# Transformer block: layer norms, multi-head attention, top-2 routed expert feed-forward

A Trainium2 kernel in raw Bass, and a series of changes to it. Each change is traced through the code, then its result is given.

The kernel runs in two phases: attention over the batches, then a feed-forward phase of shared and routed expert steps. Each engine has its own instruction stream, and counted semaphores alone order one stream against another. In the attention phase each pass of `body` works on several batches at once, with layer norm ahead of projection, projection ahead of scores, and output behind them, and the PSUM banks `misc` pass between these stages. In the feed-forward phase weights are split into high parts by ScalarE (`cut_high`) and low parts by GpSimd (`cut_low`), in two halves chosen by parity. GpSimd also scatters normalised rows from the four quarters of `rows` to expert chunks and later gathers the results, while the sync queue loads inputs and stores outputs.

## The inputs

The reference program's inputs, by name, type and shape:

~~~text
L0_attn_x: float32 [16, 512, 256]
L0_attn_Wq: float32 [256, 256]
L0_attn_bq: float32 [256]
L0_attn_Wk: float32 [256, 256]
L0_attn_bk: float32 [256]
L0_attn_Wv: float32 [256, 256]
L0_attn_bv: float32 [256]
L0_attn_gamma: float32 [256]
L0_attn_beta: float32 [256]
L0_ffn_router_w: float32 [8, 256]
L0_ffn_experts_bias: float32 [8]
L0_ffn_w1: float32 [8, 256, 512]
L0_ffn_w3: float32 [8, 256, 512]
L0_ffn_w2: float32 [8, 512, 256]
L0_ffn_sw1: float32 [1, 256, 512]
L0_ffn_sw3: float32 [1, 256, 512]
L0_ffn_sw2: float32 [1, 512, 256]
~~~

## The kernel

This version passes the check below. Parts that the changes do not touch are left out, as marked.

~~~python
from contextlib import ExitStack
import concourse.bass as bass
from concourse import mybir
ALU = mybir.AluOpType
ACT = mybir.ActivationFunctionType
AX_X = mybir.AxisListType.X
F32 = mybir.dt.float32
R32 = mybir.dt.float32r
BF16 = mybir.dt.bfloat16
U32 = mybir.dt.uint32
I32 = mybir.dt.int32
P = 128
HIGH_BITS = 0xFFFFF000
MASKED = -float(2**32)
LN1_EPS, LN2_EPS = 1e-5, 1e-8
PART_PAIRS = [(0, 0), (1, 0), (0, 1), (1, 1), (0, 2), (2, 0)]
def await_(engine, sem, count):
    if not isinstance(count, int) or count > 0:
        engine.wait_ge(sem, count)
def chain(engine, sem, per_batch):
    at = [0, 0]
    def begin(batch):
        at[:] = [batch, 0]
    def mark(ins):
        at[1] += 1
        ins.then_inc(sem, 1)
    def link(ins):
        mark(ins)
        engine.wait_ge(sem, at[0] * per_batch + at[1])
    def end():
        assert at[1] == per_batch, tuple(at)
    return begin, mark, link, end
def attention_phase(nc, t, part_dram, xn_dram, rows_dram, top, place):
    B, S, C = t["x"].shape
    H = 16
    D = C // H
    NT = S // P
    NC = C // P
    HT = H // NC
    E = t["rw"].shape[0]
    NPAIR = len(PART_PAIRS)
    ROW_MASK = NPAIR * D
    ROWS_S = ROW_MASK + 1
    ROWS_ST = ROWS_S + 2
    GROUPS, GH = H // 4, 4
    HH = H // 2
    part_scr = nc.dram_tensor("part_scr", (2, 3, NC, P, S), BF16, kind="Internal").ap()
    mask_scr = nc.dram_tensor("mask_scr", (2, S), BF16, kind="Internal").ap()
    neg_scr = nc.dram_tensor("neg_scr", (2, 2 * HH, S), BF16, kind="Internal").ap()
    with ExitStack() as ctx:
        def sb(name, shape, dt=F32):
            return ctx.enter_context(nc.sbuf_tensor(name, shape, dt))
        def ps(name, shape, dt=F32):
            return ctx.enter_context(nc.psum_tensor(name, shape, dt))
        def sem(name):
            return ctx.enter_context(nc.semaphore(name))
# ... lines 57 to 114 left out
        AUG_DMAS = 2 * NPAIR + 2
# ... lines 116 to 126 left out
        NU = len(s_units)
# ... lines 128 to 133 left out
        NPV = GROUPS * NT
        K_BANK, V_BANK, O_BANK = (1, 0, 0, 1), (0, 1, 1, 0), (0, 0, 1, 0)
        K_AT = (9, 11, 15, 17)
        S0, V1, R0, Q1, T1, D1, R1, SH, SL, REM, T2, T3, ROOT, RD, NRD, DH, DL, SUM, MEAN = (
            2, 1, 0, 3, 4, 5, 6, 7, 8, 9, 10, 11, 12, 13, 14, 15, 16, 17, 18)
        TILE_ORDER = [t_ + NC * w for t_ in range(NC) for w in range(2)]
        def unit_view(bank, heads, width):
            return bank[:, 0:heads * width].rearrange("p (h k) -> p h k", h=heads)
        def iterations(engine, body):
            def static(i):
                body(i, i % 2, 1 <= i <= B, 0 <= i < B, 0 <= i + 1 < B, 0 <= i + 2 < B, 0 <= i + 3 < B)
# ... lines 145 to 158 left out
            def load_x(b):
                sp.dma_start(x_sb[:], t["x"][b].rearrange("(t p) c -> p t c", p=P)).then_inc(x_in, 16)
# ... lines 161 to 180 left out
            def store_masks(b):
                await_(sp, mk_out, b + 1)
                sp.dma_start(mask_scr.rearrange("w (t p) -> (w t) p", p=P), mkT[:]).then_inc(mk_stored, 16)
# ... lines 184 to 201 left out
            def body(i, par, tail, attend, maxima, project, norm):
                if maxima:
                    await_(sp, st_scored, NU * i)
                    await_(sp, qk_written[1], 16 * 2 * (i + 2))
                    load_aug(i + 1, 1 - par, 1)
                if attend:
                    load_neg(i, par, 1)
                if project:
                    store_norm(i + 2)
                if norm and (not isinstance(i, int) or i + 4 < B):
                    await_(sp, a_ready, i + 4)
                    load_x(i + 4)
                if project:
                    store_parts(i + 2, 0)
                    await_(sp, qk_written[0], 16 * 2 * (i + 3))
                    store_masks(i + 2)
                if tail:
                    await_(sp, y_done, i)
                    sp.dma_start(part_dram[i - 1].rearrange("(t p) c -> p t c", p=P), y[:]).then_inc(y_stored, 16)
                if attend:
                    await_(sp, a2_ready, i)
                    await_(sp, xn_stored, 16 * (i + 1))
                    sp.dma_start(osum[:], xn_dram[i].rearrange("(t p) c -> p t c", p=P)).then_inc(res_in, 16)
                    sp.dma_start(res[:], t["x"][i].rearrange("(t p) c -> p t c", p=P)).then_inc(res_in, 16)
                if project:
                    if attend:
                        await_(sp, st_scored, NU * i + NU2)
                    load_aug(i + 2, par, 0)
                    store_parts(i + 2, 1)
                if maxima:
                    load_neg(i + 1, 1 - par, 0)
# ... lines 233 to 237 left out
        def _(pool):
# ... lines 239 to 277 left out
            def body(i, par, tail, attend, maxima, project, norm):
                if tail:
                    await_(pool, res_in, 32 * i)
                    for q in range(NT):
                        gp.tensor_tensor(res[:, q], res[:, q], beta_b[:], ALU.add).then_inc(res_ready, 1)
                    await_(pool, o_normed, GROUPS * i)
                    gp.tensor_tensor(osum[:], osum[:], y[:], ALU.add).then_inc(osum_ready, 1)
                if project:
                    second(i + 2, 0)
                    second(i + 2, 1)
                    third(i + 2, 0)
                if tail:
                    await_(pool, v2_ready, i)
                    gp.tensor_tensor(sm2[:, 3], sm2[:, 2], half[:], ALU.pow).then_inc(s2_ready, 1)
                if project:
                    third(i + 2, 1)
                if norm:
                    await_(pool, v1_ready, i + 4)
                    gp.tensor_tensor(sm[:, 2], sm[:, 1], half[:], ALU.pow).then_inc(s1_ready, 1)
                if project:
                    second(i + 2, 2)
                if tail:
                    await_(pool, y_scaled, i)
                    await_(pool, res_ready, NT * i)
                    gp.tensor_tensor(y[:], y[:], res[:], ALU.add).then_inc(y_done, 1)
                if project:
                    second(i + 2, 3)
                    third(i + 2, 2)
                    third(i + 2, 3)
                if norm:
                    quotient(i + 3)
            iterations(pool, body)
        @block.scalar
        def _(act):
            fn = nc.scalar.activation
            def exps(b, u):
                g, j, h, heads = st_units[u]
                w = S - P * j
                await_(act, st_scored, NU * b + u + 1)
                if u == first_unit[g, j]:
                    await_(act, pv_done, NPV * b + NT * g + j - 1)
                fn(pT[:, j % 2, h:h + heads, 0:w], unit_view(st_ps[u % 2], heads, w), ACT.Exp).then_inc(exp_done, 1)
            def copy_out(b, g):
                await_(act, pv_done, NPV * b + NT * (g + 1))
                await_(act, o_ps, GROUPS * b + g - 1)
                fn(oTs[:, g % 2], oT[g % 2][:], ACT.Copy).then_inc(ot_copied, 1)
            def copy_neg(b, tt):
                await_(act, neg_ps[tt], b + 1)
                await_(act, neg_stored[tt], 16 * b)
                fn(negT[:, tt], misc[1][0:2 * HH, 0:S // 2].bitcast(BF16), ACT.Copy).then_inc(neg_out[tt], 1)
            def x_high(b, c):
                await_(act, xt_ps, NC * b + c + 1)
                fn(xhl[:, 0, c], misc[1 - c][:], ACT.Copy).then_inc(xh_done, 1)
            def tile_out(b, k):
                u = TILE_ORDER[k]
                await_(act, qk_ps, 2 * NC * b + k + 1)
                if k == 0:
                    await_(act, b2_done, 2 * NC * b)
                await_(act, qk_written[k // 2], 32 * b)
                scale = float(D) ** -0.5 if u < NC else 1.0
                fn(parts[:, 0, u], misc[K_BANK[k]][:], ACT.Relu, bias=bcol[:, u:u + 1], scale=scale)
                fn(qf[:, u], misc[K_BANK[k]][:], ACT.Relu, bias=bcol[:, u:u + 1], scale=scale).then_inc(qf_ready, 1)
            await_(act, bcol_ok, 1)
            def body(i, par, tail, attend, maxima, project, norm):
                for s in range(NU):
                    if attend:
                        exps(i, s)
                    if s == 2 and tail:
                        copy_out(i - 1, 3)
                    if s == 3 and attend:
                        copy_neg(i, 1)
                    if s == 4 and maxima:
                        await_(act, v_out, NT * (i + 2))
                        await_(act, pv_done, NPV * i)
                        fn(v_aug[1 - par][:, :, :, 0:D], vtmp[:].rearrange("p t (h d) -> p t h d", h=H),
                           ACT.Relu).then_inc(vaug_done, 1)
                    if s in (5, 7) and project:
                        x_high(i + 2, (s - 5) // 2)
                    if s in K_AT and project:
                        tile_out(i + 2, K_AT.index(s))
                    if s == 12 and tail:
                        await_(act, a2_ready, i)
                        for q in range(NT):
                            last = fn(junk[:, q], y[:, q], ACT.Square, accum_out=vs[:, q:q + 1])
                        last.then_inc(vs_done, 1)
                    if s == 14 and attend:
                        copy_out(i, 0)
                    if s == 13 and project:
                        await_(act, mk_ps, i + 3)
                        await_(act, mk_stored, 16 * (i + 2))
                        fn(mkT[:], misc[1][0:2 * NT, 0:P // 2].bitcast(BF16), ACT.Copy).then_inc(mk_out, 1)
                    if s == 24 and attend:
                        copy_out(i, 1)
                    if s == 23 and maxima:
                        copy_neg(i + 1, 0)
                    if s == 8 and norm:
                        await_(act, a_ready, i + 4)
                        fn(ln_t[:], ln_a[:], ACT.Square).then_inc(sq_done, 1)
                    if s == 35 and attend:
                        copy_out(i, 2)
            iterations(act, body)
        @block.vector
        def _(dve):
# ... lines 381 to 402 left out
            setup(vec.tensor_tensor(wv[1][:, :, 0:C], wst[:, 2], wv[0][:, :, 0:C].bitcast(F32), ALU.subtract))
            await_(dve, rows_in, 16 * 7)
            for a in range(2):
                vec.tensor_copy(browp[:, C * a:C * (a + 1)].rearrange("o (t d h) -> o t d h", t=NC, h=HT),
# ... lines 407 to 414 left out
            vec.tensor_scalar(bcol[:, 0:NC], misc[1][:, 0:NC], float(D) ** -0.5, None, ALU.mult)
            vec.tensor_copy(bcol[:, NC:2 * NC], misc[1][:, NC:2 * NC]).then_inc(bcol_ok, 1)
            ln_begin, ln_mark, ln, ln_end = chain(dve, chain_ln, 40)
            neg_begin, _, neg, neg_end = chain(dve, chain_neg, 2)
# ... lines 419 to 434 left out
            def ln_mean_fold(b):
                fold(lanes[:], sm[:, SUM], ln)
# ... lines 437 to 445 left out
            def ln_var_fold(b):
                fold4(lanes[:, :, 0:4], lanes[:, :, 4:8], sm[:, SUM], ln)
                vec.tensor_scalar(sm[:, V1], sm[:, SUM], 1.0 / C, LN1_EPS, ALU.mult, ALU.add).then_inc(v1_ready, 1)
# ... lines 449 to 475 left out
            def ln_quotient_bits(b):
                vec.tensor_scalar(ln_q[:].bitcast(U32), ln_q[:].bitcast(U32), HIGH_BITS, None, ALU.bitwise_and
                                  ).then_inc(q_ready, 1)
            def ln_masks(b):
                await_(dve, normed, b + 1)
                ln(vec.tensor_reduce(lanes[:], xn[:].rearrange("p t (k l) -> p t l k", l=16), AX_X, ALU.add))
            def ln_masks_end(b):
# ... lines 483 to 486 left out
                ln_mark(vec.tensor_scalar(mk[:, 0], msk[:], 1.0, None, ALU.mult))
                vec.tensor_scalar(mk[:, 1], msk[:], 1.0, -MASKED, ALU.subtract, ALU.mult).then_inc(xn_ready, 1)
            def x_low(b, c):
                await_(dve, xh_done, NC * b + c + 1)
                vec.tensor_tensor(xhl[:, 1, c], misc[1 - c][:], xhl[:, 0, c].bitcast(F32), ALU.subtract
                                  ).then_inc(xl_done, 1)
            def second_part(b, k):
                await_(dve, r1_done, 2 * NC * b + k + 1)
                u = TILE_ORDER[k]
                vec.tensor_copy(parts[:, 1, u], r1[:, u]).then_inc(b1_done, 1)
            def values_out(b, q):
# ... lines 498 to 502 left out
                vec.tensor_tensor(vtmp[:, q], bank[:, 0:C], bv_b[:], ALU.add)
                vec.tensor_tensor(lg[:, q], bank[:, C:C + E], rbias_b[:], ALU.add).then_inc(v_out, 1)
            def find_top(b):
                dve.wait_ge(v_out, NT * (b + 1))
                vec.memset(place8[:], 0)
                for i in range(NT):
# ... lines 509 to 515 left out
                dve.wait_ge(top_chain, 3 * b + 2)
                vec.tensor_scalar(place[:, b], place8[:, :, 0:2], 1.0, None, ALU.mult).then_inc(top_chain, 1)
            def row_maximum(b, u):
                q, h, heads, keys = s_units[u]
# ... lines 520 to 529 left out
            def normalise(b, g):
                await_(dve, o_ps, GROUPS * b + g + 1)
                await_(dve, o_normed, GROUPS * b + g)
                om = misc[O_BANK[g]][:].rearrange("p (t h e) -> p t h e", t=NT, h=GH)
                vec.reciprocal(rsum[:], om[:, :, :, D]).then_inc(chain_norm, 1)
                await_(dve, chain_norm, 2 * (GROUPS * b + g) + 1)
                vec.tensor_tensor(rsum[:], rsum[:], mq[:, b].rearrange("p (t o) -> p t o", o=1).to_broadcast(
                    [P, NT, GH]), ALU.mult).then_inc(chain_norm, 1)
                await_(dve, chain_norm, 2 * (GROUPS * b + g) + 2)
                yg = y[:, :, GH * D * g:GH * D * (g + 1)].rearrange("p t (h d) -> p t h d", h=GH)
                vec.tensor_tensor(yg, om[:, :, :, 0:D], rsum[:].rearrange("p t (h o) -> p t h o", o=1).to_broadcast(
                    [P, NT, GH, D]), ALU.mult).then_inc(o_normed, 1)
            s2 = [sm2[:, k] for k in range(9)]
            def out_centre(b):
# ... lines 544 to 562 left out
            def out_gamma(b):
                for i in range(NT):
                    last = vec.scalar_tensor_tensor(y[:, i], y[:, i], sm2[:, 8, i:i + 1], gamma_b[:], ALU.mult, ALU.mult)
                last.then_inc(y_scaled, 1)
            def body(i, par, tail, attend, maxima, project, norm):
                for s in range(NU):
                    if maxima:
# ... lines 570 to 632 left out
        def _(pe):
            mm, tp = nc.tensor.matmul, nc.tensor.transpose
            await_(pe, consts_dve, 1)
            await_(pe, rows_in, 16 * 7)
            for c in range(NC):
                last = tp(misc[0][:, E * c:E * (c + 1)], rw_sb[:, P * c:P * (c + 1)], identf[0:E, 0:E])
# ... lines 639 to 644 left out
            await_(pe, bcol_ok, 1)
            def three(out, lhs, rhs, first, last):
                for n, (a, c) in enumerate(((0, 0), (0, 1), (1, 0))):
                    ins = mm(out, lhs[a], rhs[c], start=first and n == 0, stop=last and n == 2)
                return ins
            def transposes(b, c):
                for i in range(NT):
                    last = tp(misc[1 - c][:, P * i:P * (i + 1)], xn[:, i, P * c:P * (c + 1)], identf[:])
                last.then_inc(xt_ps, 1)
            def project_tile(b, k):
                u = TILE_ORDER[k]
                for c in range(NC):
                    last = three(misc[K_BANK[k]][:], [w[:, c, u] for w in wqk], [xhl[:, a, c] for a in range(2)],
                                 c == 0, c == NC - 1)
                last.then_inc(qk_ps, 1)
            def values(b, q):
                for c in range(NC):
                    last = three(misc[V_BANK[q]][:, 0:C + E], [xhl[:, a, c, P * q:P * (q + 1)] for a in range(2)],
                                 [w[:, c] for w in wv], c == 0, c == NC - 1)
                last.then_inc(v_ps, 1)
            def mask_rows(b):
                tp(misc[1][0:2 * NT, 0:P // 2].bitcast(BF16), mk[:].rearrange("p a t -> p (a t)"), identb[:]
                   ).then_inc(mk_ps, 1)
            def row_scores(b, par, u):
                if u % NU2 == 0:
                    await_(pe, aug_loaded[u // NU2], 16 * AUG_DMAS * (b + 1))
                await_(pe, s_max, 2 * NU * b + 2 * (u - 1))
                q, h0, heads, keys = s_units[u]
                v = unit_view(s_ps[u % 2], heads, keys)
                for n in range(heads):
                    mm(v[:, n], q_aug[par][0:ROWS_S, h0 + n, P * q:P * (q + 1)], k_aug[par][0:ROWS_S, h0 + n, 0:keys],
                       start=True, stop=False)
                    last = mm(v[:, n, keys - P:keys], identb[:], cmask[:, 0], start=False, stop=True)
                last.then_inc(s_scored, 1)
            def maxima_rows(b, tt):
                await_(pe, nm_ready[tt], b + 1)
                for q in range(NT):
                    last = tp(misc[1][0:2 * HH, (P // 2) * q:(P // 2) * (q + 1)].bitcast(BF16),
                              nm[:, tt, q].rearrange("p a h -> p (a h)"), identb[:])
                last.then_inc(neg_ps[tt], 1)
# ... lines 685 to 696 left out
            def weigh(b, par, g, j):
# ... lines 698 to 700 left out
                if j == 0:
                    await_(pe, ot_copied, GROUPS * b + g - 1)
                for n in range(GH):
                    last = mm(oT[g % 2][32 * n:32 * (n + 1), P * j:S], v_aug[par][:, j, GH * g + n],
# ... lines 705 to 707 left out
            def output_rows(b, g):
                await_(pe, ot_copied, GROUPS * b + g + 1)
                for i in range(NT):
                    last = tp(misc[O_BANK[g]][:, P * i:P * (i + 1)], oTs[:, g % 2, P * i:P * (i + 1)], identf[:])
                last.then_inc(o_ps, 1)
            def body(i, par, tail, attend, maxima, project, norm):
                for s in range(NU):
                    b = i + 2
                    if s == 3 and attend:
                        if tail:
                            await_(pe, o_normed, GROUPS * i - 1)
                        else:
                            await_(pe, v_out, NT * (i + 2) - 1)
                        maxima_rows(i, 1)
                    if s == 4 and tail:
                        await_(pe, v_out, NT * (min(i + 2, B) if isinstance(i, int) else i + 2))
                        await_(pe, o_normed, GROUPS * i - 2)
                        output_rows(i - 1, 3)
                    if project:
                        if s == 5:
                            await_(pe, xn_ready, b + 1)
                            await_(pe, neg_out[1], i + 1)
                            await_(pe, v_out, NT * b)
                            transposes(b, 0)
                        if s == 7:
                            await_(pe, o_normed, GROUPS * i)
                            transposes(b, 1)
                        if s == K_AT[0]:
                            await_(pe, xl_done, NC * (b + 1))
                            project_tile(b, 0)
                        if s == K_AT[1]:
                            project_tile(b, 1)
                        if s == 13:
                            await_(pe, qf_ready, 2 * NC * b + 1)
                            mask_rows(b)
                        if s == K_AT[2]:
                            await_(pe, qf_ready, 2 * NC * b + 2)
                            project_tile(b, 2)
                        if s == K_AT[3]:
                            await_(pe, mk_out, b + 1)
                            project_tile(b, 3)
                    if s == 22 and attend:
                        if project:
                            await_(pe, qf_ready, 2 * NC * b + 3)
                        await_(pe, o_normed, GROUPS * i)
                        output_rows(i, 0)
                    if s == 23 and maxima:
                        if project:
                            await_(pe, qf_ready, 2 * NC * b + 4)
                        await_(pe, neg_out[1], i + 1)
                        maxima_rows(i + 1, 0)
                    if project:
                        if s == 25:
                            await_(pe, qf_ready, 2 * NC * b + 3)
                            await_(pe, o_normed, GROUPS * i + 1)
                            values(b, 0)
                        if s == 27:
                            await_(pe, qf_ready, 2 * NC * b + 4)
                            await_(pe, neg_out[0], i + 2)
                            values(b, 1)
                    if s == 28 and attend:
                        if project:
                            await_(pe, v_out, NT * b + 1)
                        await_(pe, o_normed, GROUPS * i + 1)
                        output_rows(i, 1)
                    if project:
                        if s == 30:
                            await_(pe, v_out, NT * b + 2)
                            values(b, 2)
                        if s == 32:
                            await_(pe, v_out, NT * b + 1)
                            await_(pe, o_normed, GROUPS * i + 2)
                            values(b, 3)
                    if s == 39 and attend:
                        if project:
                            await_(pe, v_out, NT * b + 3)
                        if maxima:
                            await_(pe, neg_out[0], i + 2)
                        await_(pe, neg_out[1], i + 1)
                        output_rows(i, 2)
                    if maxima:
                        row_scores(i + 1, 1 - par, s)
# ... lines 790 to 798 left out
def routed_chunks(tokens, experts, size):
    return (2 * tokens + experts * (size - 1)) // size
def ffn_phase(nc, t, part_dram, xn_dram, rows_dram, top, place, out):
    B, S, C = t["x"].shape
    E, _, HID = t["w1"].shape
    NT, NC, NH = S // P, C // P, HID // P
    TILES = B * NT
    CHUNKS = routed_chunks(B * S, E, S)
    HALF = B // 2
    FIRST_R, FIRST_B, STEPS = HALF, HALF + CHUNKS, 2 * HALF + CHUNKS
    assert CHUNKS % 2 == 1 and HALF % 2 == 0 and HALF >= 6 and S & (S - 1) == 0
    PIECES = 6
    results_dram = nc.dram_tensor("expert_results", (CHUNKS * S, C), F32, kind="Internal").ap()
    row_list = rows_dram.rearrange("b k r c -> (b k r) c")
    with ExitStack() as ctx:
        def sb(name, shape, dt=F32):
            return ctx.enter_context(nc.sbuf_tensor(name, shape, dt))
        def ps(name, shape, dt=F32):
            return ctx.enter_context(nc.psum_tensor(name, shape, dt))
        def sem(name):
            return ctx.enter_context(nc.semaphore("f_" + name))
# ... lines 820 to 856 left out
        N_CONSTS = 5 + E
        def known(v):
            return isinstance(v, int)
        def piece(q, par):
            if q < 4:
                a, c = q // 2, q % 2
                return w_up[par][0][:, a, c], w_up[par][1][:, a, c], w_raw[:, a, HID * c:HID * (c + 1)]
            m = NH // 2 * (q - 4)
            raw = w_raw[:, 2, C * m:C * (m + NH // 2)].rearrange("p (m n) -> p m n", n=C)
            return w_dn[par][0][:, m:m + NH // 2], w_dn[par][1][:, m:m + NH // 2], raw
        def first_half(engine, step):
            for c in range(4):
                step(c, c % 2, c)
            with engine.Fori(2, HALF // 2 - 1) as pair:
                for par in range(2):
                    step(pair * 2 + par, par, pair * 2 + par)
            for c in range(HALF - 2, HALF):
                step(c, c % 2, c)
        def routed(engine, step):
            for r in range(2):
                step(FIRST_R + r, r, r)
            with engine.Fori(1, CHUNKS // 2) as pair:
                for par in range(2):
                    r = pair * 2 + par
                    step(r + FIRST_R, par, r)
            step(FIRST_R + CHUNKS - 1, 0, CHUNKS - 1)
        def second_half(engine, step):
            for i in range(HALF):
                step(FIRST_B + i, (FIRST_B + i) % 2, i)
        def completed(i):
            return [0] if i == 0 else [2 * i - 1, 2 * i]
        block = ctx.enter_context(nc.Block())
        @block.sync
        def _(sp):
# ... lines 891 to 897 left out
            def load_shared(k):
                load_w(k, t["sw1"][0], t["sw3"][0], t["sw2"][0])
            def load_routed(r):
                sp.reg_load(expert_reg, chunk_expert[0:1, bass.ds(r, 1)])
                e = sp.snap(expert_reg)
                load_w(r + 1, *(t[n].rearrange("e c n -> (e c) n")[bass.ds(e * t[n].shape[1], t[n].shape[1]), :]
                                for n in ("w1", "w3", "w2")))
            def load_x(n, src):
                if not known(n) or n:
                    sp.wait_ge(xt_ps, NC * n)
                sp.dma_start(xr[:], src.rearrange("(t p) c -> p t c", p=P)).then_inc(xr_in, 16)
            def load_acc(c, par):
                if not known(c) or c >= 2:
                    sp.wait_ge(acc_in[par], 8 * (c - par))
                place_c = c if not known(c) else c % HALF
                sp.dma_start(acc[:, place_c], part_dram[c].rearrange("(t p) c -> p t c", p=P)
                             ).then_inc(acc_in[par], 16)
            def chunk_rows(r):
                return row_list[bass.ds(r * S, S), :]
            def store_result(r):
                sp.wait_ge(y_out, r + (FIRST_R + 1))
                sp.dma_start(results_dram[bass.ds(r * S, S), :].rearrange("(t p) c -> p t c", p=P), yo[:]
                             ).then_inc(y_stored, 16)
            def store_out(c):
                sp.wait_ge(final_done, c + 1)
                sp.dma_start(out[c].rearrange("(t p) c -> p t c", p=P), acc[:, c % HALF]).then_inc(stored, 16)
            def fetch(b, quarter):
                if not known(b) or b >= 4:
                    sp.wait_ge(scattered[quarter], 8 * NT * (b - quarter))
                sp.dma_start(rows[:, quarter], xn_dram[b].rearrange("(t p) c -> p t c", p=P)
                             ).then_inc(rows_in[quarter], 16)
            def shared_step(n, par, c):
                load_acc(c, par)
                if not known(c) or c < HALF - 1:
                    load_x(n + 1, xn_dram[c + 1])
                if not known(c) or 0 < c < HALF - 1:
                    for k in range(2):
                        fetch(2 * c + (2 + k), (2 * par + 2 + k) % 4)
                if known(n) and n == 1:
                    sp.wait_ge(slots_ready, 1)
                    load_routed(0)
                if known(c) and c == HALF - 1:
                    for q in range(4):
                        sp.wait_ge(scattered[q], 16 * 2 * NT * (B // 4))
                    load_x(n + 1, chunk_rows(0))
                    load_routed(1)
            def routed_step(n, par, r):
                if known(r) and r == CHUNKS - 1:
                    load_x(n + 1, xn_dram[HALF])
                elif known(r) and r == CHUNKS - 2:
                    load_x(n + 1, chunk_rows(r + 1))
                else:
                    load_x(n + 1, chunk_rows(r + 1))
                if not known(r) or r:
                    store_result(r - 1)
            def weights_ahead(r):
                if known(r) and r == CHUNKS - 2:
                    load_shared(CHUNKS + 1)
                elif not known(r) or r < CHUNKS - 2:
                    load_routed(r + 2)
            load_shared(0)
            load_x(0, xn_dram[0])
            for b in range(4):
                fetch(b, b)
            first_half(sp, shared_step)
            for r in range(2):
                routed_step(FIRST_R + r, r, r)
                weights_ahead(r)
            with sp.Fori(1, CHUNKS // 2 - 1) as pair:
                for par in range(2):
# ... lines 968 to 970 left out
            for r in range(CHUNKS - 3, CHUNKS):
                routed_step(FIRST_R + r, r % 2, r)
                weights_ahead(r)
            def last_step(n, par, i):
                if i == 0:
                    store_result(CHUNKS - 1)
                    load_x(n + 1, xn_dram[HALF + 1])
                if i < HALF - 2:
                    load_x(n + 2, xn_dram[HALF + i + 2])
                for c in completed(i):
                    store_out(c)
                sp.wait_ge(stored, 16 * (2 * i + 1))
                load_acc(HALF + i, i % 2)
            second_half(sp, last_step)
            store_out(B - 1)
            sp.wait_ge(stored, 16 * B)
        @block.gpsimd
        def _(pool):
# ... lines 989 to 992 left out
            for k in range(E):
                gp.memset(iota[:, k:k + 1], float(k)).then_inc(consts, 1)
            pool.wait_ge(consts, 3 + E)
            gp.affine_select(out=ident[:], in_=ident[:], compare_op=ALU.is_equal, fill=0.0, base=0,
                             pattern=[[-1, P]], channel_multiplier=1).then_inc(consts, 1)
            gp.affine_select(out=tri[:], in_=tri[:], compare_op=ALU.is_ge, fill=0.0, base=-1,
                             pattern=[[1, P]], channel_multiplier=-1).then_inc(consts, 1)
            def cut_low(k, par):
                for q in range(PIECES):
                    high, low, raw = piece(q, par)
                    pool.wait_ge(w_high, k * PIECES + (q + 1))
                    gp.tensor_tensor(low, raw, high.bitcast(F32), ALU.subtract).then_inc(w_low, 1)
            def scatter(b):
                pool.wait_ge(rows_in[b % 4], 16 * (b // 4 + 1))
                for k in range(2):
                    for i in range(NT):
                        at = slot[:, k, NT * b + i:NT * b + i + 1]
                        gp.indirect_dma_start(row_list, bass.IndirectOffsetOnAxis(ap=at, axis=0), rows[:, b % 4, i],
                                              None).then_inc(scattered[b % 4], 16)
            def gather(c):
                if c >= 2:
                    pool.wait_ge(final_done, c - 1)
                for k in range(2):
                    for i in range(NT):
                        at = slot[:, k, NT * c + i:NT * c + i + 1]
                        gp.indirect_dma_start(rows[:, 2 * (c % 2) + k, i], None, results_dram,
                                              bass.IndirectOffsetOnAxis(ap=at, axis=0)
                                              ).then_inc(gathered[c % 2], 16)
            cut_low(0, 0)
            pool.wait_ge(slots_ready, 1)
            for b in range(B):
                if b == B - 1:
                    cut_low(1, 1)
                scatter(b)
            routed(pool, lambda n, par, r: cut_low(r + 2, par))
            for q in range(4):
                pool.wait_ge(scattered[q], 16 * 2 * NT * (B // 4))
            pool.wait_ge(y_stored, 16 * CHUNKS)
            for c in range(B):
                gather(c)
        @block.scalar
        def _(act):
            fn = nc.scalar.activation
            def cut_high(k, par, pieces):
                for q in pieces:
                    high, _, raw = piece(q, k % 2 if known(k) else par)
                    if q == 0:
                        act.wait_ge(w_in, 48 * (k + 1))
                    fn(high, raw, ACT.Copy).then_inc(w_high, 1)
            def tile(n, par, m):
                act.wait_ge(gu_ready, NH * n + m + 1)
                fn(sil[:, m % 2], gu[m % 2][:, 0], ACT.Silu).then_inc(silu_done, 1)
                act.wait_ge(h_done, NH * n + m + 1)
                fn(hid[par][0][:, m], hf[:, m % 2], ACT.Copy).then_inc(hh_done, 1)
            def x_high(n, par):
                for c in range(NC):
                    act.wait_ge(xt_ps, NC * n + c + 1)
                    fn(xc[par][:, 0, c], xt[:, c], ACT.Copy).then_inc(xh_done, 1)
            def step(n, par, k):
                tile(n, par, 0)
                if k is not None:
                    cut_high(k, par, (0, 1))
                tile(n, par, 1)
                if not known(n) or n < STEPS - 1:
                    x_high(n + 1, 1 - par)
                if k is not None:
                    cut_high(k, par, (2, 3))
                    act.wait_ge(y_ready, n)
                    cut_high(k, par, (4, 5))
                tile(n, par, 2)
                tile(n, par, 3)
            act.wait_ge(diff_ready, 1)
            fn(gate[:, 1], gate[:, 0], ACT.Exp).then_inc(exp_ready, 1)
            cut_high(0, 0, range(PIECES))
            x_high(0, 0)
            first_half(act, lambda n, par, c: step(n, par, 1 if known(n) and n == HALF - 2 else None))
            routed(act, lambda n, par, r: step(n, par, r + 2))
            second_half(act, lambda n, par, i: step(n, par, None))
        @block.vector
        def _(dve):
            vec = nc.vector
            _, mark, link, _ = chain(dve, route_chain, 0)
# ... lines 1075 to 1124 left out
            def tile(n, par, m):
                if not known(n) or NH * n + m >= 2:
                    dve.wait_ge(hl_done, NH * n + (m - 1))
                dve.wait_ge(silu_done, NH * n + m + 1)
                vec.tensor_tensor(hf[:, m % 2], sil[:, m % 2], gu[m % 2][:, 1], ALU.mult).then_inc(h_done, 1)
                dve.wait_ge(hh_done, NH * n + m + 1)
                vec.tensor_tensor(hid[par][1][:, m], hf[:, m % 2], hid[par][0][:, m].bitcast(F32), ALU.subtract
                                  ).then_inc(hl_done, 1)
            def x_low(n, par):
                for c in range(NC):
                    dve.wait_ge(xh_done, NC * n + c + 1)
                    vec.tensor_tensor(xc[par][:, 1, c], xt[:, c], xc[par][:, 0, c].bitcast(F32), ALU.subtract
                                      ).then_inc(xl_done, 1)
            def add_shared(n, c, par):
                dve.wait_ge(y_ready, n + 1)
                dve.wait_ge(acc_in[par], 8 * (c - par) + 16)
                at = acc[:, c] if not known(c) else acc[:, c % HALF]
                vec.tensor_tensor(at, yp[:], at, ALU.add).then_inc(y_out, 1)
            def copy_result(n, r):
                dve.wait_ge(y_ready, n + 1)
                if not known(r) or r:
                    dve.wait_ge(y_stored, 16 * r)
                vec.tensor_copy(yo[:], yp[:]).then_inc(y_out, 1)
            def step(n, par, last_result, between=None):
                tile(n, par, 0)
                last_result()
                tile(n, par, 1)
                if not known(n) or n < STEPS - 1:
                    x_low(n + 1, 1 - par)
                tile(n, par, 2)
                if between:
                    between()
                tile(n, par, 3)
            def shared_step(n, par, c):
                step(n, par, lambda: add_shared(n - 1, c - 1, 1 - par) if not known(n) or n else None)
            def routed_step(n, par, r):
                if known(r) and r == 0:
                    step(n, par, lambda: add_shared(n - 1, HALF - 1, 1))
                else:
                    step(n, par, lambda: copy_result(n - 1, r - 1))
            def complete(c, results):
                dve.wait_ge(gathered[c % 2], 16 * 2 * NT * (c // 2 + 1))
                dve.wait_ge(y_out, results)
                for k in range(2):
                    for i in range(NT):
                        at = acc[:, c % HALF, i]
                        last = vec.scalar_tensor_tensor(at, rows[:, 2 * (c % 2) + k, i],
                                                        gate[:, 3 + k, NT * c + i:NT * c + i + 1], at,
                                                        ALU.mult, ALU.add)
                    if k == 0:
                        last.then_inc(final_chain, 1)
                        dve.wait_ge(final_chain, c + 1)
                last.then_inc(final_done, 1)
            def last_step(n, par, i):
                if i == 0:
                    step(n, par, lambda: copy_result(n - 1, CHUNKS - 1))
                else:
                    step(n, par, lambda: add_shared(n - 1, HALF + i - 1, (HALF + i - 1) % 2),
                         lambda: complete(completed(i)[0], n))
                complete(completed(i)[-1], n)
            x_low(0, 0)
            first_half(dve, shared_step)
            routed(dve, routed_step)
            second_half(dve, last_step)
            add_shared(STEPS - 1, B - 1, 1)
            complete(B - 1, STEPS)
        @block.tensor
        def _(pe):
            mm, tp = nc.tensor.matmul, nc.tensor.transpose
            PRODUCTS = ((0, 0), (0, 1), (1, 0))
            def transposes(n):
                pe.wait_ge(xr_in, 16 * (n + 1))
                if not known(n) or n:
                    pe.wait_ge(xl_done, NC * n)
                for c in range(NC):
                    for i in range(NT):
                        last = tp(xt[:, c, P * i:P * (i + 1)], xr[:, i, P * c:P * (c + 1)], ident[:])
                    last.then_inc(xt_ps, 1)
# ... lines 1203 to 1227 left out
            def down_parity(k, par):
                return k % 2 if known(k) else 1 - par
            def step(n, par, k, k_last):
                wpar = k % 2 if known(k) else 1 - par
                pe.wait_ge(w_low, PIECES * k + 4)
                pe.wait_ge(xl_done, NC * (n + 1))
                up(n, 0, par, wpar)
                if not known(n) or n:
                    down(n - 1, 1 - par, k_last)
                up(n, 1, par, wpar)
                if not known(n) or n < STEPS - 1:
                    transposes(n + 1)
                up(n, 2, par, wpar)
                up(n, 3, par, wpar)
# ... lines 1242 to 1252 left out
def program(nc, t, out):
    B, S, C = t["x"].shape
    E, NT = t["rw"].shape[0], S // P
    part_dram = nc.dram_tensor("attention_sum", (B, S, C), F32, kind="Internal").ap()
    xn_dram = nc.dram_tensor("layernorm_rows", (B, S, C), F32, kind="Internal").ap()
    rows_each = -(-routed_chunks(B * S, E, S) * S // (2 * B * P)) * P
    rows_dram = nc.dram_tensor("expert_rows", (B, 2, rows_each, C), F32, kind="Internal").ap()
    with nc.sbuf_tensor("top", [P, B, NT, 2], F32) as top, nc.sbuf_tensor("place", [P, B, NT, 2], F32) as place:
        attention_phase(nc, t, part_dram, xn_dram, rows_dram, top, place)
        ffn_phase(nc, t, part_dram, xn_dram, rows_dram, top, place, out)
_INS = {"x": "L0_attn_x", "wq": "L0_attn_Wq", "bq": "L0_attn_bq", "wk": "L0_attn_Wk", "bk": "L0_attn_bk",
# ... lines 1264 to 1266 left out
def kernel(**inputs):
# ... lines 1268 to 1273 left out
    for short, name in _INS.items():
        a = _np.ascontiguousarray(inputs[name])
        arrays[f"in_{name}_dram"] = a
        args[short] = nc.dram_tensor(f"in_{name}_dram", a.shape, _mybir.dt.from_np(a.dtype), kind="ExternalInput").ap()
    out = nc.dram_tensor("out_0_dram", args["x"].shape, F32, kind="ExternalOutput").ap()
# ... lines 1279 to 1282 left out
~~~

## The check

Each version is built for the chip and then run in the instruction-level simulator with its race detector on. The run must end, and the outputs must be finite and agree with the reference within bounds. A version can fail by a data race (a PSUM bank conflict among them), a semaphore race, a deadlock, NaN or inf, wrong values, a read of memory that it has not written, or a refusal by the build. The simulator fills memory that was never written with NaN and refuses most reads of bytes that still belong to an earlier tile.

## Change 1, to the kernel above

This one passes the check and is taken as given; some later changes start from it.

~~~diff
--- before.py
+++ after.py
@@ -1002,6 +1002,9 @@
                     high, low, raw = piece(q, par)
                     pool.wait_ge(w_high, k * PIECES + (q + 1))
                     gp.tensor_tensor(low, raw, high.bitcast(F32), ALU.subtract).then_inc(w_low, 1)
+            def fetch(b):
+                pool.dma_start(rows[:, b % 4], xn_dram[b].rearrange("(t p) c -> p t c", p=P)
+                               ).then_inc(rows_in[b % 4], 16)
             def scatter(b):
                 pool.wait_ge(rows_in[b % 4], 16 * (b // 4 + 1))
                 for k in range(2):
~~~

## Change 2, to the kernel above

~~~diff
--- before.py
+++ after.py
@@ -974,9 +974,8 @@
             def last_step(n, par, i):
                 if i == 0:
                     store_result(CHUNKS - 1)
-                    load_x(n + 1, xn_dram[HALF + 1])
-                if i < HALF - 2:
-                    load_x(n + 2, xn_dram[HALF + i + 2])
+                if i < HALF - 1:
+                    load_x(n + 1, xn_dram[HALF + i + 1])
                 for c in completed(i):
                     store_out(c)
                 sp.wait_ge(stored, 16 * (2 * i + 1))
@@ -1035,7 +1034,7 @@
             fn = nc.scalar.activation
             def cut_high(k, par, pieces):
                 for q in pieces:
-                    high, _, raw = piece(q, k % 2 if known(k) else par)
+                    high, _, raw = piece(q, par)
                     if q == 0:
                         act.wait_ge(w_in, 48 * (k + 1))
                     fn(high, raw, ACT.Copy).then_inc(w_high, 1)
@@ -1152,8 +1151,6 @@
                 if not known(n) or n < STEPS - 1:
                     x_low(n + 1, 1 - par)
                 tile(n, par, 2)
-                if between:
-                    between()
                 tile(n, par, 3)
             def shared_step(n, par, c):
                 step(n, par, lambda: add_shared(n - 1, c - 1, 1 - par) if not known(n) or n else None)
@@ -1179,9 +1176,9 @@
                 if i == 0:
                     step(n, par, lambda: copy_result(n - 1, CHUNKS - 1))
                 else:
-                    step(n, par, lambda: add_shared(n - 1, HALF + i - 1, (HALF + i - 1) % 2),
-                         lambda: complete(completed(i)[0], n))
-                complete(completed(i)[-1], n)
+                    step(n, par, lambda: add_shared(n - 1, HALF + i - 1, (HALF + i - 1) % 2))
+                for c in completed(i):
+                    complete(c, n)
             x_low(0, 0)
             first_half(dve, shared_step)
             routed(dve, routed_step)
~~~

The change makes `last_step` load `xr` one step ahead throughout, runs both `complete` calls after the step's last tile, and has `cut_high` choose its buffers by `par`. Two things are to be checked: whether `load_x(n + 1)` is issued without waiting on work that needs it, and whether `cut_high` for `k` = 1 writes the `w_up` and `w_dn` halves that `cut_low(1, 1)` reads.

`load_x(n + 1, xn_dram[HALF + i + 1])` waits for `xt_ps` ≥ NC * (n + 1), which `transposes(n)` gives in PE step n - 1. It stands ahead of `store_out`, whose `final_done` comes from `complete`, now after step n on VectorE. So the rows that step n transposes are requested before the sync queue waits on step n's `complete` calls, and this place holds.

`HALF` is even, so `k` = 1 is cut at step HALF - 2 with `par` = 0, and `piece(q, par)` now names `w_up[0]` and `w_dn[0]`. Those hold the shared weights from `cut_high(0, 0, range(PIECES))`, which the first-half steps still use. The cut follows `tile(n, par, 0)`, whose `gu_ready` count covers, of step n, only `up(n, 0, par, wpar)`; its own wait is on `w_in`. The PE's `up(n, 1, par, wpar)` reads `w_up[0]` with nothing ordering it against that overwrite.

`cut_low(1, 1)` also takes high parts from half 1, which nothing filled. That read waits for `w_high` ≥ 7 behind all earlier batches' scatters; the PE's read waits for neither.

Verdict: it fails with a data race.

Result: the version failed with a data race.

~~~text
RaceCondition: Single-core race (core 0)
READ(w_up_h0) without proper synchronization with prior op WRITE(w_up_h0) which is Activation instruction #1144, but this READ is only synchronized with Activation instructions through #1141.
Prior Instruction I-11872 : ACT Activation wait:S[f_w_in]>=96 out=[dt.float32r@w_up_h0_set:[[2048, 128], [1, 512]]] in=[dt.float32@w_raw_set:[[3072, 128], [1, 512]], 0, 1, 0] func=ActivationFunctionType.Copy  update:S[f_w_high]++1
Current Instruction I-13885 :  PE Matmult wait:S[f_h_done]>=24 out=[dt.float32@gu1_set:[[1024, 128], [1, 512]]] in=[dt.float32r@xc0_set:[[2048, 128], [1, 512]], dt.float32r@w_up_h0_set+128:[[2048, 128], [1, 128]]] start_tensor_calc=True stop_tensor_calc=False tile_size=(128, 128) tile_position=(0, 0) 
~~~

## Change 3, on top of change 1

~~~diff
--- before.py
+++ after.py
@@ -921,18 +921,10 @@
             def store_out(c):
                 sp.wait_ge(final_done, c + 1)
                 sp.dma_start(out[c].rearrange("(t p) c -> p t c", p=P), acc[:, c % HALF]).then_inc(stored, 16)
-            def fetch(b, quarter):
-                if not known(b) or b >= 4:
-                    sp.wait_ge(scattered[quarter], 8 * NT * (b - quarter))
-                sp.dma_start(rows[:, quarter], xn_dram[b].rearrange("(t p) c -> p t c", p=P)
-                             ).then_inc(rows_in[quarter], 16)
             def shared_step(n, par, c):
                 load_acc(c, par)
                 if not known(c) or c < HALF - 1:
                     load_x(n + 1, xn_dram[c + 1])
-                if not known(c) or 0 < c < HALF - 1:
-                    for k in range(2):
-                        fetch(2 * c + (2 + k), (2 * par + 2 + k) % 4)
                 if known(n) and n == 1:
                     sp.wait_ge(slots_ready, 1)
                     load_routed(0)
@@ -957,8 +949,6 @@
                     load_routed(r + 2)
             load_shared(0)
             load_x(0, xn_dram[0])
-            for b in range(4):
-                fetch(b, b)
             first_half(sp, shared_step)
             for r in range(2):
                 routed_step(FIRST_R + r, r, r)
@@ -974,9 +964,8 @@
             def last_step(n, par, i):
                 if i == 0:
                     store_result(CHUNKS - 1)
-                    load_x(n + 1, xn_dram[HALF + 1])
-                if i < HALF - 2:
-                    load_x(n + 2, xn_dram[HALF + i + 2])
+                if i < HALF - 1:
+                    load_x(n + 1, xn_dram[HALF + i + 1])
                 for c in completed(i):
                     store_out(c)
                 sp.wait_ge(stored, 16 * (2 * i + 1))
@@ -1012,6 +1001,10 @@
                         at = slot[:, k, NT * b + i:NT * b + i + 1]
                         gp.indirect_dma_start(row_list, bass.IndirectOffsetOnAxis(ap=at, axis=0), rows[:, b % 4, i],
                                               None).then_inc(scattered[b % 4], 16)
+                if b + 3 < B:
+                    if b:
+                        pool.wait_ge(scattered[(b - 1) % 4], 16 * 2 * NT * ((b - 1) // 4 + 1))
+                    fetch(b + 3)
             def gather(c):
                 if c >= 2:
                     pool.wait_ge(final_done, c - 1)
@@ -1022,11 +1015,12 @@
                                               bass.IndirectOffsetOnAxis(ap=at, axis=0)
                                               ).then_inc(gathered[c % 2], 16)
             cut_low(0, 0)
+            for b in range(3):
+                fetch(b)
             pool.wait_ge(slots_ready, 1)
             for b in range(B):
-                if b == B - 1:
-                    cut_low(1, 1)
                 scatter(b)
+            cut_low(1, 1)
             routed(pool, lambda n, par, r: cut_low(r + 2, par))
             for q in range(4):
                 pool.wait_ge(scattered[q], 16 * 2 * NT * (B // 4))
@@ -1038,7 +1032,7 @@
             fn = nc.scalar.activation
             def cut_high(k, par, pieces):
                 for q in pieces:
-                    high, _, raw = piece(q, k % 2 if known(k) else par)
+                    high, _, raw = piece(q, par)
                     if q == 0:
                         act.wait_ge(w_in, 48 * (k + 1))
                     fn(high, raw, ACT.Copy).then_inc(w_high, 1)
@@ -1068,7 +1062,7 @@
             fn(gate[:, 1], gate[:, 0], ACT.Exp).then_inc(exp_ready, 1)
             cut_high(0, 0, range(PIECES))
             x_high(0, 0)
-            first_half(act, lambda n, par, c: step(n, par, 1 if known(n) and n == HALF - 2 else None))
+            first_half(act, lambda n, par, c: step(n, par, 1 if known(n) and n == HALF - 1 else None))
             routed(act, lambda n, par, r: step(n, par, r + 2))
             second_half(act, lambda n, par, i: step(n, par, None))
         @block.vector
@@ -1148,15 +1142,13 @@
                 if not known(r) or r:
                     dve.wait_ge(y_stored, 16 * r)
                 vec.tensor_copy(yo[:], yp[:]).then_inc(y_out, 1)
-            def step(n, par, last_result, between=None):
+            def step(n, par, last_result):
                 tile(n, par, 0)
                 last_result()
                 tile(n, par, 1)
                 if not known(n) or n < STEPS - 1:
                     x_low(n + 1, 1 - par)
                 tile(n, par, 2)
-                if between:
-                    between()
                 tile(n, par, 3)
             def shared_step(n, par, c):
                 step(n, par, lambda: add_shared(n - 1, c - 1, 1 - par) if not known(n) or n else None)
@@ -1182,9 +1174,9 @@
                 if i == 0:
                     step(n, par, lambda: copy_result(n - 1, CHUNKS - 1))
                 else:
-                    step(n, par, lambda: add_shared(n - 1, HALF + i - 1, (HALF + i - 1) % 2),
-                         lambda: complete(completed(i)[0], n))
-                complete(completed(i)[-1], n)
+                    step(n, par, lambda: add_shared(n - 1, HALF + i - 1, (HALF + i - 1) % 2))
+                for c in completed(i):
+                    complete(c, n)
             x_low(0, 0)
             first_half(dve, shared_step)
             routed(dve, routed_step)
~~~

The change moves the `rows` loads from the sync queue to `gpsimd`, cuts the first routed weights one step later by `par`, and simplifies the order in `last_step`. Two things are to be checked: whether `fetch(b + 3)` waits until the scatters of batch `b - 1` have finished reading its quarter, and whether `cut_high` at `HALF - 1` fills the buffers that `cut_low(1, 1)` reads.

`fetch(b + 3)` writes quarter (b + 3) % 4, the one `scatter(b - 1)` read. A scatter issues 2 * NT = 8 indirect DMAs of 16, so 128 per batch. By then (b - 1) // 4 + 1 batches have used that quarter, and `16 * 2 * NT * ((b - 1) // 4 + 1)` is everything issued on it. Batches 0 to 3 find their quarters unused. With the sync queue's `fetch` gone, a quarter has one load outstanding, so `rows_in[b % 4]` at `16 * (b // 4 + 1)` means batch b has landed.

`HALF` is even, so step HALF - 1 has `par` = 1 and `cut_high` fills `w_up[1]` and `w_dn[1]`, idle until then. `cut_low(1, 1)` waits for `w_high` 7 to 12 and reads those pieces; no scatter waits on it. In `routed`, k = r + 2 has the parity of `par`, so later cuts keep their halves.

In `last_step`, `load_x(n + 1, ...)` precedes the `store_out` waits, so step n's transposes have their rows before `complete` is needed.

Verdict: it passes the check.

Result: the version passed the check.

## Change 4, on top of change 1

~~~diff
--- before.py
+++ after.py
@@ -930,9 +930,6 @@
                 load_acc(c, par)
                 if not known(c) or c < HALF - 1:
                     load_x(n + 1, xn_dram[c + 1])
-                if not known(c) or 0 < c < HALF - 1:
-                    for k in range(2):
-                        fetch(2 * c + (2 + k), (2 * par + 2 + k) % 4)
                 if known(n) and n == 1:
                     sp.wait_ge(slots_ready, 1)
                     load_routed(0)
@@ -1012,6 +1009,10 @@
                         at = slot[:, k, NT * b + i:NT * b + i + 1]
                         gp.indirect_dma_start(row_list, bass.IndirectOffsetOnAxis(ap=at, axis=0), rows[:, b % 4, i],
                                               None).then_inc(scattered[b % 4], 16)
+                if b + 3 < B:
+                    if b:
+                        pool.wait_ge(scattered[(b - 1) % 4], 16 * 2 * NT * ((b - 1) // 4 + 1))
+                    fetch(b + 3)
             def gather(c):
                 if c >= 2:
                     pool.wait_ge(final_done, c - 1)
@@ -1022,11 +1023,12 @@
                                               bass.IndirectOffsetOnAxis(ap=at, axis=0)
                                               ).then_inc(gathered[c % 2], 16)
             cut_low(0, 0)
+            for b in range(3):
+                fetch(b)
             pool.wait_ge(slots_ready, 1)
             for b in range(B):
-                if b == B - 1:
-                    cut_low(1, 1)
                 scatter(b)
+            cut_low(1, 1)
             routed(pool, lambda n, par, r: cut_low(r + 2, par))
             for q in range(4):
                 pool.wait_ge(scattered[q], 16 * 2 * NT * (B // 4))
@@ -1038,7 +1040,7 @@
             fn = nc.scalar.activation
             def cut_high(k, par, pieces):
                 for q in pieces:
-                    high, _, raw = piece(q, k % 2 if known(k) else par)
+                    high, _, raw = piece(q, par)
                     if q == 0:
                         act.wait_ge(w_in, 48 * (k + 1))
                     fn(high, raw, ACT.Copy).then_inc(w_high, 1)
@@ -1068,7 +1070,7 @@
             fn(gate[:, 1], gate[:, 0], ACT.Exp).then_inc(exp_ready, 1)
             cut_high(0, 0, range(PIECES))
             x_high(0, 0)
-            first_half(act, lambda n, par, c: step(n, par, 1 if known(n) and n == HALF - 2 else None))
+            first_half(act, lambda n, par, c: step(n, par, 1 if known(n) and n == HALF - 1 else None))
             routed(act, lambda n, par, r: step(n, par, r + 2))
             second_half(act, lambda n, par, i: step(n, par, None))
         @block.vector
~~~

The change issues `rows` loads from `gpsimd`, drops those in the sync engine's `shared_step`, and cuts the first routed weights one step later by `par`. Two things are to be checked: whether `cut_high` at `HALF - 1` fills the buffers that `cut_low(1, 1)` reads, and whether `rows_in[b % 4]` reaching `16 * (b // 4 + 1)` means that no load of that quarter is outstanding.

`HALF` is even, so step HALF - 1 runs with `par` = 1. There `piece(q, par)` names `w_up[1]` and `w_dn[1]`, idle until then, and `cut_low(1, 1)` waits for `w_high` 7 to 12 and reads the same pieces. This place holds.

The sync queue keeps `for b in range(4):` with `fetch(b, b)`, which waits for nothing when b < 4. GpSimd now issues `fetch(0)`, `fetch(1)` and `fetch(2)` after `cut_low(0, 0)`, whose waits are on `w_high` alone. Both loads of batch 0 write `rows[:, 0]`, and no wait on `rows_in[0]` stands between them. The Trainium skill's page "DMA: Bandwidth & Descriptors" gives a waited completion semaphore as the only order between two DMAs, so the writes race.

The doubled loads spoil the count as well. Batch 0 alone brings `rows_in[0]` to 32, the value `scatter(4)` waits for, so on a chip that scatter can pass before batch 4 has landed. The write conflict is met first, because GpSimd's `fetch(0)` precedes every scatter.

Verdict: it fails with a data race.

Result: the version failed with a data race.

~~~text
RaceCondition: Single-core race (core 0)
WRITE(rows) without proper synchronization with prior op WRITE(rows) that updates f_rows_in0 to 16, but this WRITE only waited on f_rows_in0 >= 0. Both are SDMA packets (numbered per (queue, engine) ring, over the whole run, in the order their producers registered them): prior is packets on HWDGE queue of SP (qSPDynamicHW) engines 0,1,2,3,4,5,6,7,8,9,10,11,12,13,14,15 (#718 on engine 0); current is packets on SWDGE queue 0 (qPoolDynamic) engines 0,1,2,3,4,5,6,7,8,9,10,11,12,13,14,15 (#0 on engine 0): different DMA queues, and nothing but a waited semaphore orders packets across queues. Remedy: [cut]
[cut]
~~~

## Change 5, on top of change 3

~~~diff
--- before.py
+++ after.py
@@ -658,11 +658,16 @@
                                  c == 0, c == NC - 1)
                 last.then_inc(qk_ps, 1)
             def values(b, q):
+                if q < 2:
+                    await_(pe, qf_ready, 2 * NC * b + 2 * NC - 1 + q)
+                else:
+                    await_(pe, v_out, NT * b + q - 1)
                 for c in range(NC):
-                    last = three(misc[V_BANK[q]][:, 0:C + E], [xhl[:, a, c, P * q:P * (q + 1)] for a in range(2)],
+                    last = three(misc[1 - q % 2][:, 0:C + E], [xhl[:, a, c, P * q:P * (q + 1)] for a in range(2)],
                                  [w[:, c] for w in wv], c == 0, c == NC - 1)
                 last.then_inc(v_ps, 1)
             def mask_rows(b):
+                await_(pe, v_out, NT * b + NT - 1)
                 tp(misc[1][0:2 * NT, 0:P // 2].bitcast(BF16), mk[:].rearrange("p a t -> p (a t)"), identb[:]
                    ).then_inc(mk_ps, 1)
             def row_scores(b, par, u):
@@ -712,75 +717,36 @@
                 last.then_inc(o_ps, 1)
             def body(i, par, tail, attend, maxima, project, norm):
                 for s in range(NU):
-                    b = i + 2
                     if s == 3 and attend:
-                        if tail:
-                            await_(pe, o_normed, GROUPS * i - 1)
-                        else:
-                            await_(pe, v_out, NT * (i + 2) - 1)
+                        await_(pe, o_normed, GROUPS * i - 1)
+                        await_(pe, neg_out[0], i + 1)
                         maxima_rows(i, 1)
                     if s == 4 and tail:
-                        await_(pe, v_out, NT * (min(i + 2, B) if isinstance(i, int) else i + 2))
                         await_(pe, o_normed, GROUPS * i - 2)
                         output_rows(i - 1, 3)
                     if project:
-                        if s == 5:
-                            await_(pe, xn_ready, b + 1)
-                            await_(pe, neg_out[1], i + 1)
-                            await_(pe, v_out, NT * b)
-                            transposes(b, 0)
-                        if s == 7:
-                            await_(pe, o_normed, GROUPS * i)
-                            transposes(b, 1)
-                        if s == K_AT[0]:
-                            await_(pe, xl_done, NC * (b + 1))
-                            project_tile(b, 0)
-                        if s == K_AT[1]:
-                            project_tile(b, 1)
-                        if s == 13:
-                            await_(pe, qf_ready, 2 * NC * b + 1)
-                            mask_rows(b)
-                        if s == K_AT[2]:
-                            await_(pe, qf_ready, 2 * NC * b + 2)
-                            project_tile(b, 2)
-                        if s == K_AT[3]:
-                            await_(pe, mk_out, b + 1)
-                            project_tile(b, 3)
-                    if s == 22 and attend:
+                        if s in (5, 7):
+                            transposes(i + 2, (s - 5) // 2)
+                        if s in (8, 9, 11, 13):
+                            project_tile(i + 2, (8, 9, 11, 13).index(s))
+                        if s in (14, 15, 16, 17):
+                            values(i + 2, s - 14)
+                        if s == 18:
+                            mask_rows(i + 2)
+                    if s == 21 and attend:
                         if project:
-                            await_(pe, qf_ready, 2 * NC * b + 3)
+                            await_(pe, v_out, NT * (i + 3))
                         await_(pe, o_normed, GROUPS * i)
                         output_rows(i, 0)
-                    if s == 23 and maxima:
+                    if s == 25 and maxima:
                         if project:
-                            await_(pe, qf_ready, 2 * NC * b + 4)
+                            await_(pe, mk_out, i + 3)
                         await_(pe, neg_out[1], i + 1)
                         maxima_rows(i + 1, 0)
-                    if project:
-                        if s == 25:
-                            await_(pe, qf_ready, 2 * NC * b + 3)
-                            await_(pe, o_normed, GROUPS * i + 1)
-                            values(b, 0)
-                        if s == 27:
-                            await_(pe, qf_ready, 2 * NC * b + 4)
-                            await_(pe, neg_out[0], i + 2)
-                            values(b, 1)
                     if s == 28 and attend:
-                        if project:
-                            await_(pe, v_out, NT * b + 1)
                         await_(pe, o_normed, GROUPS * i + 1)
                         output_rows(i, 1)
-                    if project:
-                        if s == 30:
-                            await_(pe, v_out, NT * b + 2)
-                            values(b, 2)
-                        if s == 32:
-                            await_(pe, v_out, NT * b + 1)
-                            await_(pe, o_normed, GROUPS * i + 2)
-                            values(b, 3)
                     if s == 39 and attend:
-                        if project:
-                            await_(pe, v_out, NT * b + 3)
                         if maxima:
                             await_(pe, neg_out[0], i + 2)
                         await_(pe, neg_out[1], i + 1)
~~~

The change reorders the tensor engine's projection work, running `values` and then `mask_rows` right after `project_tile`, and moves or drops several waits. Two things are to be checked: whether `transposes` and `project_tile` touch `xn`, `xhl` and `misc` only after `xn_ready`, `xl_done` and `qf_ready` allow it, and whether `qk_ps`, `v_ps` and `mk_ps` are raised in an order the other engines' waits can follow.

At i = -3 the PE's printed branches are all off, and at i = -2 only those under `project` are on, for batch 0. The new body issues `transposes(0, 0)`, `transposes(0, 1)` and `project_tile(0, 0)` with no wait, since neither function holds one. `xhl` is filled by `x_high`, which waits for `xt_ps` on ScalarE behind iteration -3's `a_ready` wait, and by `x_low`, which waits for `xh_done`. With `await_(pe, xl_done, NC * (b + 1))` gone, the matmuls at s = 8 read `xhl` straight behind the transposes, before either has written it. The `xn_ready` wait is dropped too, but `xn`'s writers are not printed; `xhl`'s are, and both stand behind these transposes.

ScalarE waits for `mk_ps` ≥ 1 at s = 13, ahead of `tile_out(0, 2)` at s = 15, so `qf_ready` stays at 2. `values(0, 0)` waits for `qf_ready` ≥ 3 at s = 14, with `mask_rows(0)` behind it at s = 18. That circle is a second fault, later on the PE queue than the `xhl` read.

Verdict: it reads memory that it has not written, or goes out of bounds.

Result: the version read memory that it had not written, or went out of bounds.

~~~text
RuntimeError: Attempt to read data for sbuf tensor xhl (id: 43) accessed memory that's uninitialized
~~~
